# A change to a kernel

A Trainium2 kernel in raw Bass. Each change is traced through the code before it is run; then its result is given, and at the end why.

## The inputs

From the reference program:

~~~python
kernel_name = 'mk_xattn_seq_d2_seqx_r4_8b08bb'
~~~

The reference program's inputs, by name, type and shape:

~~~text
x: float32 [8, 112, 512]
ctx_2048: float32 [8, 375, 512]
mask_BxS2_bf1: bool [8, 375]
L0_xattn_ln1_w: float32 [512]
L0_xattn_ln1_b: float32 [512]
L0_xattn_q_w: float32 [512, 512]
L0_xattn_q_b: float32 [512]
L0_xattn_k_w: float32 [512, 512]
L0_xattn_k_b: float32 [512]
L0_xattn_v_w: float32 [512, 512]
L0_xattn_v_b: float32 [512]
L0_xattn_cproj_w: float32 [512, 512]
L0_xattn_cproj_b: float32 [512]
L0_xattn_ln2_w: float32 [512]
L0_xattn_ln2_b: float32 [512]
L0_xattn_fc_w: float32 [512, 2048]
L0_xattn_fc_b: float32 [2048]
L0_xattn_proj_w: float32 [2048, 512]
L0_xattn_proj_b: float32 [512]
L1_xattn_ln1_scale: float32 [512]
L1_xattn_ln1_offset: float32 [512]
L1_xattn_wq1: float32 [512, 2048]
L1_xattn_bq1: float32 [2048]
L1_xattn_wk1: float32 [512, 2048]
L1_xattn_bk1: float32 [2048]
L1_xattn_wv1: float32 [512, 2048]
L1_xattn_bv1: float32 [2048]
L1_xattn_wo1: float32 [2048, 512]
L1_xattn_bo1: float32 [512]
L1_xattn_bias_k1: float32 [1, 1, 16, 128]
L1_xattn_bias_v1: float32 [1, 1, 16, 128]
L1_xattn_ln2_scale: float32 [512]
L1_xattn_ln2_offset: float32 [512]
L1_xattn_wq2: float32 [512, 2048]
L1_xattn_bq2: float32 [2048]
L1_xattn_wk2: float32 [512, 2048]
L1_xattn_bk2: float32 [2048]
L1_xattn_wv2: float32 [512, 2048]
L1_xattn_bv2: float32 [2048]
L1_xattn_wo2: float32 [2048, 512]
L1_xattn_bo2: float32 [512]
L1_xattn_bias_k2: float32 [1, 1, 16, 128]
L1_xattn_bias_v2: float32 [1, 1, 16, 128]
L1_xattn_ln_mlp_scale: float32 [512]
L1_xattn_ln_mlp_offset: float32 [512]
L1_xattn_w_fc1: float32 [512, 2048]
L1_xattn_b_fc1: float32 [2048]
L1_xattn_w_fc2: float32 [2048, 512]
L1_xattn_b_fc2: float32 [512]
~~~

## The kernel

This version passes the check below. Parts that the changes do not touch are left out, as marked.

~~~python
from contextlib import ExitStack
import concourse.bass as bass
from concourse import mybir
F32 = mybir.dt.float32
F32R = mybir.dt.float32r
U8 = mybir.dt.uint8
ACT = mybir.ActivationFunctionType
ALU = mybir.AluOpType
AX_X = mybir.AxisListType.X
ds = bass.ds
P = 128
NB = 8
LQ = 112
LK = 375
KW = LK + 1
D = 512
DT = D // P
ROWS = NB * LQ
RT = ROWS // P
# ... lines 20 to 23 left out
NT = 4
# ... lines 25 to 39 left out
MLP_CHUNKS = [(0, 512), (512, 384)]
CHUNK_MAX = 512
HIDDEN = 4 * len(MLP_CHUNKS)
X_PARTS = [(0, 4), (4, RT)]
# ... lines 44 to 46 left out
        self.layer, self.sub = layer, sub
# ... lines 48 to 66 left out
class Place:
    def __init__(self, att, a, group, pair, parity, final=False):
        self.att, self.a, self.group, self.pair, self.parity = att, a, group, pair, parity
        self.b = 2 * pair + parity
        self.swap = isinstance(self.b, int) and self.b == NB - 1
        self.last_block = att.layer == 1 and isinstance(group, int) and group == GROUPS - 1
        self.first = NB * a + self.b
        self.final_pair = final
        self.final = final and self.swap
        blocks = a * GROUPS + group
        self.batch = att.batch0 + blocks * NB + self.b
        self.same_parity = att.batch0 // 2 + blocks * PAIRS + pair
        self.block = blocks
        self.tile = self.batch * NT
        self.unit = att.units_before(self.tile)
        self.stores = blocks * PAIRS + pair
        self.block_a = A_K0 if att.layer == 0 else A_L1 + 2 + PER_LAYER * a + group
        self.block_b = B_V0 if att.layer == 0 else B_L1 + 2 + PER_LAYER * a + group
    def next(self):
        if self.swap:
            return Place(self.att, self.a, self.group + 1, 0, 0)
        if self.parity:
            return Place(self.att, self.a, self.group, self.pair + 1, 0, self.final_pair)
        return Place(self.att, self.a, self.group, self.pair, 1, self.final_pair)
    def key(self, t):
        if t < NT:
            return self, t
        return None if self.final else (self.next(), t - NT)
    def after(self, batches):
        if batches == 0:
            return self
        return None if self.final else self.next().after(batches - 1)
    def split_column(self, t):
        return self.att.split_slots.get((self.b, t)) if isinstance(self.b, int) else None
    def split_columns_b(self, t):
        return self.att.split_slots_b.get((self.b, t), ()) if isinstance(self.b, int) else ()
    def column(self, kind, t):
        if self.att.layer == 0:
            return kind[0] + t
        return N_CB1 * self.a + kind[1] + NT * self.group + t
ATT0 = Attention(0, SUB0, 0, 0, 0)
ATT1 = Attention(1, 1, NB * NT, NB * NT * SUB0, NB)
def wait(eng, sem, value):
    if isinstance(value, int) and value <= 0:
        return
    eng.wait_ge(sem, value)
def build(nc, x_in, ctx_in, mask_in, blocks_a, blocks_b, vec_a, vec_b, value_rows, value_bias_rows, row_bias, eye, out):
    q_scr = nc.dram_tensor("q_scratch", [GROUPS, NB, P, NT * LQ], F32).ap()
    o_scr = nc.dram_tensor("o_scratch", [GROUPS, NB, P, NT * LQ], F32).ap()
    xv_scr = nc.dram_tensor("extra_value_scratch", [2, GROUPS, D], F32).ap()
    with ExitStack() as ctx:
# ... lines 118 to 121 left out
        ctx_raw = [sb(f"ctx_raw{i}", [P, DT * KW]) for i in range(2)]
# ... lines 123 to 131 left out
        w_raw = [sb(f"w_raw_{s}", [P, DT, D]) for s in "ab"]
        w = [[sb(f"w_{s}_{h}", [P, DT, D], F32R) for h in ("hi", "lo")] for s in "ab"]
        cs = [[sb(f"cs{i}_{h}", [P, DT * CHUNK_MAX], F32R) for h in ("hi", "lo")] for i in range(2)]
# ... lines 135 to 156 left out
        x_in_sem = [sem(f"x_in{i}") for i in range(2)]
# ... lines 158 to 160 left out
        w_in = [sem(f"w_in_{s}") for s in "ab"]
        w_hi = [sem(f"w_hi_{s}") for s in "ab"]
        w_lo = [sem(f"w_lo_{s}") for s in "ab"]
        ln_stat, ln_agg, ln_std, ln_rstd, ln_xhat, ln_turn, ln_act, ln_hi, ln_lo = (
            sem("ln_" + n) for n in ("stat", "agg", "std", "rstd", "xhat", "turn", "act", "hi", "lo"))
        bias_in, bias_add = sem("bias_in"), sem("bias_add")
        q_mm, q_act, q_hi, q_lo = (sem("q_" + n) for n in ("mm", "act", "hi", "lo"))
        q_out = [sem(f"q_out{i}") for i in range(4)]
        q_in = [sem(f"q_in{i}") for i in range(2)]
        cs_hi, cs_lo = sem("cs_hi"), sem("cs_lo")
        k_mm, k_hi, k_lo, k_extra = sem("k_mm"), sem("k_hi"), sem("k_lo"), sem("k_extra")
        v_mm, v_ev = sem("v_mm"), sem("v_ev")
# ... lines 173 to 186 left out
        def schedule(eng, ln, contexts, query, attend_first, attend, project, mlp):
# ... lines 188 to 197 left out
            with eng.Fori(0, 2) as a:
                ln(2 + a, 5 * RT + 4 * RT * a)
                contexts(ATT1, a)
                for half in range(GROUPS // 2):
                    for slot, first in ((0, A_L1), (1, B_L1)):
                        group = 2 * half + slot
                        query(1, a, group, slot, PER_LAYER * a + half + first, 1 + 4 * a + group,
# ... lines 205 to 216 left out
        def batches(eng, att, a, prologue, one_batch):
            def pair(group, p, final=False):
                for parity in range(2):
                    one_batch(Place(att, a, group, p, parity, final))
            prologue(Place(att, a, 0, 0, 0))
            if att.layer == 0:
# ... lines 223 to 234 left out
        def fill(place, t, j):
            kind, *part = FILL[t][j]
            if kind == KEY:
                tile = place.key(t + 2)
                return (KEY, (*tile, part)) if tile else (None, None)
            return (None, None) if place.final else (VALUE, (place.next(), *part))
        def value_parts(place, t):
            return ([], []) if place.final else place.att.value_parts[place.swap].get(t, ([], []))
        def mlp_block(m, fg):
            return (A_M0, A_M1)[m] + fg, (B_M0, B_M1)[m] + fg
        def has_pending(e):
            return not (isinstance(e, int) and e == 0)
        def pending(e):
            if isinstance(e, int) and e == 1:
                return 1, B_M0, RT
            return 1, B_L1 + PER_LAYER * (e - 2), 5 * RT + 4 * RT * (e - 2)
        def landing(c):
            return cs[c // 2][c % 2][:, 0:OUT_CHUNKS[c][1] * NT * LQ].bitcast(F32)
# ... lines 253 to 256 left out
        def split_place(part, c):
            b0, nb = OUT_CHUNKS[c]
            return act_t[part][:, :, b0 * LQ:(b0 + nb) * LQ].rearrange("p t (b r) -> p b t r", b=nb)
        def skip(*_, **__):
            return
# ... lines 262 to 268 stand in the diff
            return col_b if att.layer else col_a
        @block.sync
        def _(sp):
            def load_block(slot, n, columns=range(NT)):
                if not exists(slot, n):
                    return
                src = (blocks_a, blocks_b)[slot][ds(n, 1)].rearrange("o p (k n) -> (o p) k n", k=DT)
                for t in columns:
                    wait(sp, w_lo[slot], 4 * (n - 1) + t + 1)
                    part = slice(t * P, (t + 1) * P)
                    sp.dma_start(w_raw[slot][:, :, part], src[:, :, part]).then_inc(w_in[slot], 16)
            def ln(e, x0):
# ... lines 281 to 283 left out
                if isinstance(e, int) and e in (1, 4):
                    load_pending(e)
            def load_pending(e):
                slot, n, _ = pending(e)
                load_block(slot, n + 1)
            def load_context(place):
                wait(sp, cs_lo, DT * (place.batch - 1))
                sp.sem_inc(sp_waited, 1)
                sp.dma_start(ctx_raw[place.parity][:],
                             ctx_in[ds(place.b, 1)].rearrange("o p f -> (o p) f")).then_inc(ctx_in_sem[place.parity], 16)
            def contexts(att, a):
                if att.layer == 0:
                    load_block(0, 1)
                    return
                for parity in range(2):
                    load_context(Place(att, a, 0, 0, parity))
            def query(layer, a, group, slot, n, step, norm=None):
                for i in range(2 * NT):
                    t, half = i % NT, i // NT
                    sp.wait_ge(q_act, 8 * step + i + 1)
                    dst = q_scr[ds(group, 1), half * 4:half * 4 + 4, :, t * LQ:(t + 1) * LQ]
                    sp.dma_start(dst.rearrange("o b p r -> p (o b) r"), staged(i).rearrange("p (b r) -> p b r", b=NB // 2))\
# ... lines 306 to 311 stand in the diff
                wait(sp, s_mm, place.att.units_before(place.tile - NT))
                src = q_scr[ds(place.group, 1), ds(place.b, 1)].rearrange("g b p f -> (g b p) f")
                sp.dma_start(q[place.parity][1][:].bitcast(F32), src).then_inc(q_in[place.parity], 16)
            def load_extra_value(place, buf):
                wait(sp, av_mm, place.tile - NT * (1 - buf))
                src = xv_scr[ds(place.a, 1), ds(place.group, 1)].rearrange("a g f -> (a g) f")
                sp.dma_start(v[buf][LK - 256:LK - 255, 2, :], src).then_inc(xv_in[buf], 16)
            def attend_of(att, a):
                def prologue(place):
# ... lines 321 to 328 stand in the diff
                    after = None if place.final else place.next()
                    if after:
                        load_q(after)
                    if place.after(2):
                        load_context(place.after(2))
                    if att.layer == 0 and isinstance(place.b, int) and place.b == 0:
                        load_block(1, 1)
                    if place.swap:
                        if after:
                            load_extra_value(after, 0)
                        load_block(0, place.block_a + 2)
                        load_block(1, place.block_b + 2)
                    if att.layer == 0:
                        return
                    if place.last_block:
# ... lines 344 to 346 left out
                        wait(sp, first_in, 16 * place.first)
                        dst = act_t[1][:, :, ds(place.b * LQ, LQ)].bitcast(F32)
                        src = o_scr[0, ds(place.b, 1)].rearrange("b p (t r) -> (b p) t r", t=NT)
                        sp.sem_inc(sp_waited, 1)
                        sp.dma_start(dst, src).then_inc(first_in, 16)
                    sp.wait_ge(o_ev, NT * place.batch + NT)
                    dst = o_scr[ds(place.group, 1), ds(place.b, 1)].rearrange("g b p f -> (g b p) f")
                    sp.dma_start(dst, o[place.parity][:, 0:NT * LQ]).then_inc(o_out[place.parity], 16)
                    if place.swap and after:
                        load_extra_value(after, 1)
                batches(sp, att, a, prologue, one_batch)
            def project(layer, a, group, slot, n, step, x0, norm=None):
                for g in {0: (1, 2), 1: (3,)}.get(group, ()) if layer else ():
                    for i in range(2):
                        sp.wait_ge(o_out[i], 16 * PAIRS * GROUPS * (a + 1))
                    for c, (b0, nb) in enumerate(OUT_CHUNKS):
                        if g > 1:
                            sp.wait_ge(p_lo, 3 * (3 * a + g - 2) + c + 1)
                        src = o_scr[g, b0:b0 + nb].rearrange("b p f -> p b f")
                        sp.dma_start(landing(c).rearrange("p (b f) -> p b f", b=nb), src).then_inc(p_in[c], 16)
                if layer and group + 1 < GROUPS:
                    load_block(slot, n + 2)
            def mlp(m, fg, e, x0, norm=None, before=None):
                na, nb = mlp_block(m, fg)
                load_block(0, na + 2)
                if norm is None:
                    load_block(1, nb + 2)
                if isinstance(fg, int) and m == 1 and fg == 3:
                    for r in range(RT):
                        sp.wait_ge(x_add, x0 + r + 1)
                        sp.dma_start(out[r * P:(r + 1) * P, :], x[:, r, :]).then_inc(stored, 16)
                    sp.wait_ge(stored, 16 * RT)
            sp.dma_start(ident[:], eye).then_inc(vecs_in, 16)
            sp.dma_start(prob[0][0:N_CA, 0:P], vec_a).then_inc(vecs_in, 16)
# ... lines 381 to 396 stand in the diff
        def _(pool):
            def split_lo(slot, n, subs=range(NT)):
                if not exists(slot, n):
                    return
                for s in subs:
                    pool.wait_ge(w_hi[slot], 4 * n + s + 1)
                    part = slice(s * P, (s + 1) * P)
                    pool.tensor_tensor(w[slot][1][:, :, part], w_raw[slot][:, :, part], w[slot][0][:, :, part],
                                       ALU.subtract).then_inc(w_lo[slot], 1)
            def ln(e, x0):
# ... lines 407 to 412 stand in the diff
            def context_lo(place):
                pool.wait_ge(cs_hi, place.batch + 1)
                for c in range(DT):
                    part = slice(c * KW, (c + 1) * KW)
# ... lines 417 to 423 stand in the diff
                    for t in range(NT):
                        if t == 2 and place.after(2):
                            context_lo(place.after(2))
                        split_lo(1, place.block_b + 1, place.split_columns_b(t))
                batches(pool, ATT0, 0, skip, one_batch)
            def attend(a):
                def extra_key(place, t):
# ... lines 431 to 433 left out
                    pool.tensor_copy(k[t % 2][0][:, LK:KW], xk[0][:, ds(col, 1)])
                    pool.tensor_copy(k[t % 2][1][:, LK:KW], xk[1][:, ds(col, 1)]).then_inc(k_extra, 1)
# ... lines 436 to 438 left out
                def one_batch(place):
                    for t in range(NT):
# ... lines 441 to 443 left out
                        if t == 1 and place.after(2):
                            context_lo(place.after(2))
                        split_lo(1, place.block_b + 1, place.split_columns_b(t))
                batches(pool, ATT1, a, prologue, one_batch)
            def project(layer, a, group, slot, n, step, x0, norm=None):
                if layer and group + 1 < GROUPS:
                    split_lo(slot, n + 1)
            def mlp(m, fg, e, x0, norm=None, before=None):
                na, nb = mlp_block(m, fg)
# ... lines 453 to 458 stand in the diff
        @block.scalar
        def _(act):
            def split_hi(slot, n, subs, free):
                if not exists(slot, n) or not subs:
                    return
                act.wait_ge(w_in[slot], 16 * NT * (n + 1))
                for s in subs:
                    if free:
                        act.wait_ge(*free(s))
                    act.activation(w[slot][0][:, :, s * P:(s + 1) * P], w_raw[slot][:, :, s * P:(s + 1) * P],
                                   ACT.Identity).then_inc(w_hi[slot], 1)
            def deviation(e, r):
                act.wait_ge(ln_agg, RT * e + r + 1)
                act.sem_inc(act_waited, 1)
                act.activation(std[:, r:r + 1], mean_var[:, r, 1:2], ACT.Sqrt, bias=eps_column[:, 0:1]).then_inc(ln_std, 1)
            def scaled(e, r):
                act.wait_ge(ln_turn, RT * e + r + 1)
                wait(act, ln_lo, RT * e + r - 1)
                act.sem_inc(act_waited, 1)
                for c in range(DT):
                    last = act.activation(o[r % 2][:, c * P:(c + 1) * P], ps_t[r % 2][:, c * P:(c + 1) * P], ACT.Identity,
                                          bias=col_a[:, ds(C_LN + 8 * e + 4 + c, 1)],
                                          scale=col_a[:, ds(C_LN + 8 * e + c, 1)])
                last.then_inc(ln_act, 1)
            def split_pending(e, subs):
                slot, n, products = pending(e)
# ... lines 485 to 496 stand in the diff
                    t, half = i % NT, i // NT
                    col = (N_CB1 * a + C_BQ1 if layer else C_BQ0) + NT * group + t
                    act.wait_ge(q_mm, 8 * step + i + 1)
                    if norm is not None and staged_late(i):
                        act.wait_ge(ln_lo, RT * norm + RT)
                    wait(act, q_out[i % 4], 16 * (2 * step + half))
                    act.sem_inc(act_waited, 1)
                    act.activation(staged(i), ps_y[i % 4][:, 0:HALF], ACT.Identity, scale=scale,
# ... lines 505 to 515 stand in the diff
                n = KEY_TILES[i][1]
                act.wait_ge(v_mm, 3 * place.batch + i + 1)
                wait(act, av_mm, place.tile - NT)
                act.activation(v[place.parity][0:n, i, :], ps_v[0:n, :], ACT.Identity).then_inc(v_ev, 1)
            def split_q(place):
                act.wait_ge(q_in[place.parity], 16 * place.same_parity + 16)
                act.activation(q[place.parity][0][:], q[place.parity][1][:].bitcast(F32), ACT.Identity).then_inc(q_hi, 1)
            def attend_first():
                def key_hi(place, t):
                    tile = place.tile + t
                    act.wait_ge(k_mm, tile + 1)
                    wait(act, s_mm, ATT0.units_before(tile - 1))
                    act.sem_inc(act_waited, 1)
                    act.activation(k[t % 2][0][:], ps_k[:, 0:KW], ACT.Identity,
# ... lines 530 to 537 left out
                                   bias=max_neg[0:LQ, j:j + 1], scale=-1.0,
                                   accum_out=prob_sum[0:LQ, j:j + 1]).then_inc(s_exp, 1)
                def output_hi(place, t):
                    act.wait_ge(av_mm, place.tile + t + 1)
# ... lines 542 to 556 stand in the diff
                            turned(place, t, j)
                            if place.key(t + 1):
                                exp(*place.key(t + 1), j)
                            kind, part = fill(place, t, j)
                            if kind == KEY and part[2][1] == DT:
                                key_hi(*part[0:2])
                            if kind == VALUE and part[3] == DT:
                                value_out(*part[0:2])
                        output_hi(place, t)
                        if place.split_column(t) is not None:
                            split_hi(0, place.block_a + 1, [place.split_column(t)],
                                     lambda s: (k_mm, place.tile + NT * (1 - place.parity) + s + 1))
                        split_hi(1, place.block_b + 1, place.split_columns_b(t),
                                 lambda s: (v_mm, 3 * (place.batch + 1 - place.parity) + 3))
                        if t == 1 and not place.final:
                            split_q(place.next())
                batches(act, ATT0, 0, prologue, one_batch)
            def attend(a):
# ... lines 575 to 581 left out
                def value_ends(place, parts):
                    for i, _, end in parts:
                        if end == DT:
                            value_out(place.next(), i)
# ... lines 586 to 589 left out
                def exp(place, t):
# ... lines 591 to 593 left out
                    act.activation(prob[buf][0:LQ, 0:KW], ps_s[buf][0:LQ, 0:KW], ACT.Exp,
                                   bias=max_neg[0:LQ, buf:buf + 1],
                                   accum_out=prob_sum[0:LQ, buf:buf + 1]).then_inc(s_exp, 1)
                def output(place, t):
                    act.wait_ge(av_mm, place.tile + t + 1)
                    if t == 0:
                        wait(act, o_out[place.parity], 16 * place.stores)
                    act.sem_inc(act_waited, 1)
                    act.activation(o[place.parity][:, t * LQ:(t + 1) * LQ], ps_o[t % 2][:, 0:LQ],
                                   ACT.Identity, bias=col_b[:, ds(place.column((C_BV0, C_BV1), t), 1)])\
                        .then_inc(o_ev, 1)
                def first_outputs(place):
                    rows = ds(place.b * LQ, LQ)
                    act.wait_ge(first_in, 16 * place.first + 16)
# ... lines 608 to 610 left out
                def prologue(place):
                    key_hi(place, 0)
                    value_out(place, 0)
                    key_hi(place, 1)
                    value_out(place, 1)
                    split_q(place)
                    value_out(place, 2)
# ... lines 618 to 642 left out
            def project(layer, a, group, slot, n, step, x0, norm=None):
# ... lines 644 to 651 left out
                for r in range(RT if norm is not None else 0):
                    if r >= 2:
                        scaled(norm, r - 2)
                    deviation(norm, r)
            def mlp(m, fg, e, x0, norm=None, before=None):
                na, nb = mlp_block(m, fg)
                for c, (r0, nr) in enumerate(MLP_CHUNKS):
                    for f in range(4):
# ... lines 660 to 667 left out
                        for row in later_rows(before).get(f, ()) if c == 0 else ():
                            scaled(before, row)
                        if c == 0 and before is not None and f >= 2:
                            split_pending(before, (2 * f - 4, 2 * f - 3))
                for r in range(3 if norm is not None else 0):
                    deviation(norm, r)
                split_hi(0, na + 1, range(4), lambda s: (h_mm, HIDDEN * (4 * m + fg) + HIDDEN - 4 + s + 1))
                if norm is None:
                    split_hi(1, nb + 1, range(4), lambda s: (y_mm, x0 + RT))
                for r in range(3, RT if norm is not None else 0):
                    deviation(norm, r)
                    for row in TURNS_LATE[r]:
                        scaled(norm, row)
# ... lines 681 to 683 left out
        def _(dve):
            def split_lo(slot, n, subs):
                if not exists(slot, n):
                    return
                for s in subs:
                    dve.wait_ge(w_hi[slot], 4 * n + s + 1)
                    part = slice(s * P, (s + 1) * P)
                    dve.tensor_tensor(w[slot][1][:, :, part], w_raw[slot][:, :, part], w[slot][0][:, :, part],
                                      ALU.subtract).then_inc(w_lo[slot], 1)
# ... lines 693 to 698 left out
            def reciprocal_deviation(e, r):
                dve.wait_ge(ln_std, RT * e + r + 1)
                dve.reciprocal(rstd[:, r:r + 1], std[:, r:r + 1]).then_inc(ln_rstd, 1)
            def normalized(e, r):
                dve.wait_ge(ln_rstd, RT * e + r + 1)
                wait(dve, ln_turn, RT * e + r - 1)
                dve.tensor_scalar(xhat[r % 2][:], x[:, r, :], mean_var[:, r, 0:1], rstd[:, r:r + 1],
                                  ALU.subtract, ALU.mult).then_inc(ln_xhat, 1)
            def halves(e, r):
                z = o[r % 2][:].rearrange("p (k n) -> p k n", k=DT)
                dve.wait_ge(ln_act, RT * e + r + 1)
                dve.tensor_copy(act_t[0][:, :, r * P:(r + 1) * P], z).then_inc(ln_hi, 1)
                dve.wait_ge(ln_hi, RT * e + r + 1)
                dve.tensor_tensor(act_t[1][:, :, r * P:(r + 1) * P], z, act_t[0][:, :, r * P:(r + 1) * P],
# ... lines 713 to 735 stand in the diff
                for t in range(NT):
                    split_lo(slot, n + 1, [t])
# ... lines 738 to 747 stand in the diff
                dve.tensor_tensor(q[place.parity][1][:], q[place.parity][1][:].bitcast(F32), q[place.parity][0][:],
                                  ALU.subtract).then_inc(q_lo, 1)
            def normalize(unit, p, col, keys):
                dve.wait_ge(s_exp, unit + 1)
# ... lines 752 to 755 left out
            def attend_first():
                def key_lo(place, t):
                    dve.wait_ge(k_hi, place.tile + t + 1)
                    dve.scalar_tensor_tensor(out=k[t % 2][1][:], in0=ps_k[:, 0:KW], scalar=col_a[:, C_BK0 + t:C_BK0 + t + 1],
                                             in1=k[t % 2][0][:], op0=ALU.add, op1=ALU.subtract).then_inc(k_lo, 1)
                def mask_keys(place):
                    dve.tensor_scalar(key_add[:], mask_u8[:, ds(place.b * LK, LK)], -1.0, LARGEST,
                                      ALU.add, ALU.mult).then_inc(key_masked, 1)
                    dve.wait_ge(key_masked, place.batch + 1)
# ... lines 765 to 776 left out
                def output_lo(place, t):
                    rows = ds(place.b * LQ, LQ)
                    dve.wait_ge(o_ev, place.tile + t + 1)
                    dve.scalar_tensor_tensor(out=act_t[1][:, t, rows], in0=ps_o0[:, 0:LQ],
                                             scalar=col_a[:, C_BV0 + t:C_BV0 + t + 1], in1=act_t[0][:, t, rows],
                                             op0=ALU.add, op1=ALU.subtract).then_inc(o_lo, 1)
# ... lines 783 to 791 stand in the diff
                            normalized_0(place, 0, j - 1)
                    normalized_0(place, 0, SUB0 - 1)
                def one_batch(place):
                    for t in range(NT):
                        following = place.key(t + 1)
                        for j in range(SUB0):
# ... lines 798 to 801 left out
                            kind, part = fill(place, t, j)
                            if kind == KEY and part[2][1] == DT:
                                key_lo(*part[0:2])
                            if (t, j) == (2, 0) and place.after(2):
                                wait(dve, k_mm, place.after(2).tile - NT)
                                context_hi(place.after(2))
# ... lines 808 to 810 left out
                        if place.split_column(t) is not None:
                            split_lo(0, place.block_a + 1, [place.split_column(t)])
                        if t == 1 and not place.final:
                            split_q(place.next())
                batches(dve, ATT0, 0, prologue, one_batch)
            def attend(a):
                def key_lo(place, t):
                    dve.wait_ge(k_hi, place.tile + t + 1)
                    dve.scalar_tensor_tensor(out=k[t % 2][1][:, 0:LK], in0=ps_k[:, 0:LK],
                                             scalar=col_b[:, ds(place.column((C_BK0, C_BK1), t), 1)],
                                             in1=k[t % 2][0][:, 0:LK], op0=ALU.add, op1=ALU.subtract).then_inc(k_lo, 1)
                def maximum(place, t):
                    dve.wait_ge(s_mm, place.unit + t + 1)
                    dve.tensor_reduce(max_neg[0:LQ, t % 2:t % 2 + 1], ps_s[t % 2][0:LQ, 0:KW], AX_X, ALU.max,
                                      negate=True).then_inc(s_max, 1)
                def normalized_1(place, t):
                    normalize(place.unit + t, prob[t % 2], t % 2, KW)
                def first_outputs(place):
                    rows = ds(place.b * LQ, LQ)
                    dve.wait_ge(first_hi, place.first + 1)
                    dve.tensor_tensor(act_t[1][:, :, rows], act_t[1][:, :, rows].bitcast(F32), act_t[0][:, :, rows],
                                      ALU.subtract).then_inc(first_lo, 1)
                def prologue(place):
                    key_lo(place, 0)
                    key_lo(place, 1)
                    split_q(place)
# ... lines 837 to 841 left out
                def one_batch(place):
                    for t in range(NT):
# ... lines 844 to 848 left out
                        if place.split_column(t) is not None:
                            split_lo(0, place.block_a + 1, [place.split_column(t)])
# ... lines 851 to 879 left out
            def project(layer, a, group, slot, n, step, x0, norm=None):
                more = layer and group + 1 < GROUPS
                for r in range(RT):
# ... lines 883 to 886 left out
                    if more and r + 1 in CHUNK_FREE:
                        c = CHUNK_FREE.index(r + 1)
                        dve.wait_ge(p_hi, 3 * (3 * a + group) + c + 1)
                        dve.tensor_tensor(split_place(1, c), landing(c).rearrange("p (b t r) -> p b t r", t=NT, r=LQ),
                                          split_place(0, c), ALU.subtract).then_inc(p_lo, 1)
                if norm is not None:
                    norm_tail(norm, (RT - 2,))
            def mlp(m, fg, e, x0, norm=None, before=None):
                na, nb = mlp_block(m, fg)
                def hidden(c):
                    r0, nr = MLP_CHUNKS[c]
                    wait(dve, y_mm, x0)
                    for f in range(4):
# ... lines 900 to 904 left out
                        dve.tensor_tensor(lo, prob[f % 2][:, 0:nr], hi, ALU.subtract).then_inc(h_lo, 1)
                        if before is not None and (c, f) == (0, 0):
                            halves(before, RT - 1)
                def add_chunk(c):
                    r0, nr = MLP_CHUNKS[c]
                    for r in range(r0 // P, (r0 + nr) // P):
                        if norm is not None and r == 3:
                            for row in (0, 1):
                                reciprocal_deviation(norm, row)
                                normalized(norm, row)
                        if norm is not None and r > 2:
# ... lines 916 to 918 left out
                        if norm is not None:
# ... lines 920 to 926 left out
                if norm is not None:
# ... lines 928 to 944 left out
            dve.tensor_tensor(extra[1], by_layer[0][:, :, C_XK1:N_CB1], extra[0], ALU.subtract).then_inc(vec_split, 1)
            dve.wait_ge(vecs_in, 16 * 5)
            dve.tensor_tensor(key_add[0:32, 0:P], prob[0][0:32, 2 * P:3 * P], prob[0][0:32, 3 * P:4 * P],
                              ALU.subtract).then_inc(xv_diff, 1)
            schedule(dve, ln, contexts, query, attend_first, attend, project, mlp)
        @block.tensor
        def _(pe):
            def product(out, stationary, moving, first, last):
                (w_h, w_l), (m_h, m_l) = stationary, moving
                pe.matmul(out, w_h, m_h, start=first, stop=False)
                pe.matmul(out, w_h, m_l, start=False, stop=False)
                return pe.matmul(out, w_l, m_h, start=False, stop=last)
            def turn_row(e, r):
                pe.wait_ge(ln_xhat, RT * e + r + 1)
                wait(pe, ln_act, RT * e + r - 1)
                if isinstance(e, int) and e == 0:
                    pe.wait_ge(vec_ev, 4)
                for c in range(DT):
                    last = pe.transpose(ps_t[r % 2][:, c * P:(c + 1) * P], xhat[r % 2][:, c * P:(c + 1) * P], ident[:])
                last.then_inc(ln_turn, 1)
            def ln(e, x0):
# ... lines 966 to 971 stand in the diff
                    if t == 0 and norm is not None:
# ... lines 973 to 978 stand in the diff
                                       [act_t[s][:, c, half * HALF:(half + 1) * HALF] for s in range(2)],
                                       c == 0, c == DT - 1)
                    last.then_inc(q_mm, 1)
                    for row in later_rows(norm).get(i, ()):
                        turn_row(norm, row)
            def context_ready(place):
                pe.wait_ge(cs_hi, place.batch + 1)
                pe.wait_ge(cs_lo, DT * place.batch + DT)
            def key(place, t, part=(0, DT)):
                if part[0] == 0:
# ... lines 989 to 992 left out
                for c in range(*part):
                    last = product(ps_k[:, 0:KW],
                                   [w[0][s][:, c, t * P:(t + 1) * P] for s in range(2)],
                                   [cs[place.parity][s][:, c * KW:(c + 1) * KW] for s in range(2)],
                                   c == 0, c == DT - 1)
                if part[1] == DT:
                    last.then_inc(k_mm, 1)
            def value(place, i, start=0, end=DT):
                if start == 0:
                    if i == 0:
                        context_ready(place)
                        pe.wait_ge(w_lo[1], 4 * place.block_b + 4)
                    wait(pe, v_ev, 3 * place.batch + i)
                k0, n = KEY_TILES[i]
                for c in range(start, end):
                    last = product(ps_v[0:n, :],
                                   [cs[place.parity][s][:, c * KW + k0:c * KW + k0 + n] for s in range(2)],
                                   [w[1][s][:, c, :] for s in range(2)], c == 0, c == DT - 1)
                if end == DT:
                    last.then_inc(v_mm, 1)
            def attend_first():
                def score_quad(place, t):
                    pe.wait_ge(k_lo, place.tile + t + 1)
                    if t == 0:
                        pe.wait_ge(q_lo, place.batch + 1)
                    wait(pe, s_max, place.unit + SUB0 * t)
                    for i, (q_s, k_s) in enumerate(((0, 0), (0, 1), (1, 0))):
                        for j in range(SUB0):
                            rows = slice(HD0 * j, HD0 * (j + 1))
                            last = pe.matmul(ps_s0[j][0:LQ, 0:KW], q[place.parity][q_s][rows, t * LQ:(t + 1) * LQ],
# ... lines 1023 to 1025 left out
                def turn(place, t, j):
# ... lines 1027 to 1029 left out
                    for i, n in enumerate(ATT0.vals()):
# ... lines 1031 to 1033 left out
                def weighted(place, t):
                    if t == 0:
                        pe.wait_ge(v_ev, 3 * place.batch + 3)
                    wait(pe, o_lo, place.tile + t)
                    pe.wait_ge(t_ev, place.unit + SUB0 * (t + 1))
                    for i, n in enumerate(ATT0.vals()):
                        for j in range(SUB0):
                            rows = slice(HD0 * j, HD0 * (j + 1))
                            last = pe.matmul(ps_o0[rows, 0:LQ],
                                             v[place.parity][0:n, i, t * P + rows.start:t * P + rows.stop],
                                             prob_t[j][0:n, i * LQ:(i + 1) * LQ], start=(i == 0), stop=(i == 2))
# ... lines 1045 to 1057 stand in the diff
                            score_quad(*place.key(t + 1))
                        for j in range(SUB0):
                            turn(place, t, j)
                            kind, part = fill(place, t, j)
                            if kind == KEY:
                                key(*part)
                            if kind == VALUE:
                                value(*part)
                        weighted(place, t)
                batches(pe, ATT0, 0, prologue, one_batch)
            def attend(a):
                def scores(place, t):
# ... lines 1070 to 1072 left out
                    if t == 0:
                        pe.wait_ge(q_lo, place.batch + 1)
                    wait(pe, s_exp, unit - 1)
                    product(ps_s[buf][0:LQ, 0:KW], [q[place.parity][s][:, t * LQ:(t + 1) * LQ] for s in range(2)],
                            [k[buf][s][:] for s in range(2)], True, True).then_inc(s_mm, 1)
                def turn(place, t):
# ... lines 1079 to 1081 left out
                    for i, n in enumerate(ATT1.vals()):
# ... lines 1083 to 1085 left out
                def weighted(place, t):
                    if t == 0:
                        pe.wait_ge(v_ev, 3 * place.batch + 3)
                        pe.wait_ge(xv_in[place.parity], 16 * place.block + 16)
                    wait(pe, o_ev, NT * place.batch + t - 1)
                    pe.wait_ge(t_ev, place.unit + t + 1)
                    for i, n in enumerate(ATT1.vals()):
                        last = pe.matmul(ps_o[t % 2][:, 0:LQ], v[place.parity][0:n, i, t * P:(t + 1) * P],
                                         prob_t[t % 2][0:n, i * LQ:(i + 1) * LQ], start=(i == 0), stop=(i == 2))
                    last.then_inc(av_mm, 1)
                def prologue(place):
                    pe.wait_ge(q_act, 8 * (1 + 4 * (a + 1)) - 2)
                    key(place, 0)
                    value(place, 0)
                    key(place, 1)
                    value(place, 1)
                    pe.wait_ge(q_act, 8 * (1 + 4 * (a + 1)))
                    value(place, 2)
# ... lines 1104 to 1107 left out
                def one_batch(place):
                    for t in range(NT):
                        for part in value_parts(place, t)[0]:
                            value(place.next(), *part)
# ... lines 1112 to 1147 left out
            def mlp(m, fg, e, x0, norm=None, before=None):
                na, nb = mlp_block(m, fg)
                def up(c):
                    r0, nr = MLP_CHUNKS[c]
                    pe.wait_ge(ln_lo, RT * e + (r0 + nr) // P)
# ... lines 1153 to 1162 left out
                def down(c):
                    r0, nr = MLP_CHUNKS[c]
# ... lines 1165 to 1185 left out
def kernel(**inputs):
# ... lines 1187 to 1206 left out
    blocks_a, blocks_b = np.stack(a), np.stack(b)
# ... lines 1208 to 1233 left out
~~~

## The check

Each version is built for the chip and then run in the instruction-level simulator with its race detector on. The run must end, and the outputs must be finite and agree with the reference within bounds. A version can fail by a data race, a semaphore race, a deadlock, NaN or inf, wrong values, a read of memory that it has not written, or a refusal by the build. The simulator fills memory that was never written with NaN and refuses most reads of bytes that still belong to an earlier tile.

## Change 1, to the kernel above

~~~diff
--- before.py
+++ after.py
@@ -262,7 +262,7 @@
         def later_rows(norm):
             if norm is None:
                 return {}
-            return {0: (4, 5) if isinstance(norm, int) and norm == 0 else (5,), 1: (6,)}
+            return {0: (5,), 1: (6,)}
         def exists(slot, n):
             return not isinstance(n, int) or n < (N_A, N_B)[slot]
         def cols(att):
@@ -306,6 +306,10 @@
                         .then_inc(q_out[i % 4], 16)
                     if layer and norm is not None and i == 3:
                         load_pending(norm)
+                    if not layer and i == 6:
+                        for j in range(4):
+                            sp.wait_ge(q_out[j], 16)
+                        load_q(Place(ATT0, 0, 0, 0, 0))
                     if half:
                         load_block(slot, n + 2, [t])
             def load_q(place):
@@ -321,8 +325,8 @@
                     for i in range(4):
                         sp.wait_ge(q_out[i], 16 * 2 * (1 + 4 * (a + 1) if att.layer else 1))
                     sp.sem_inc(sp_waited, 1)
-                    load_q(place)
                     if att.layer == 1:
+                        load_q(place)
                         for buf in range(2):
                             load_extra_value(place, buf)
                 def one_batch(place):
@@ -381,16 +385,22 @@
             sp.dma_start(prob[0][:, P:2 * P], vec_b).then_inc(vecs_in, 16)
             sp.dma_start(prob[0][0:32, 2 * P:3 * P], value_rows).then_inc(vecs_in, 16)
             sp.dma_start(prob[0][0:32, 3 * P:4 * P], value_bias_rows).then_inc(vecs_in, 16)
-            for i, (r0, r1) in enumerate(X_PARTS):
+            def load_x(i):
+                r0, r1 = X_PARTS[i]
                 src = x_in[r0 * P:r1 * P, :].rearrange("(r p) d -> p r d", p=P)
                 sp.dma_start(x[:, r0:r1, :], src).then_inc(x_in_sem[i], 16)
+            def load_first_block(slot):
+                src = (blocks_a, blocks_b)[slot][0].rearrange("p (k n) -> p k n", k=DT)
+                for c in range(DT):
+                    sp.dma_start(w_raw[slot][:, c, :], src[:, c, :]).then_inc(w_in[slot], 16)
+            load_x(0)
+            load_context(Place(ATT0, 0, 0, 0, 0))
+            load_first_block(1)
+            load_x(1)
+            load_first_block(0)
+            load_context(Place(ATT0, 0, 0, 0, 1))
             sp.wait_ge(xv_diff, 1)
             sp.dma_start(xv_scr.rearrange("a g (t n) -> (a g t) n", n=P), key_add[0:32, 0:P]).then_inc(xv_out, 16)
-            sp.wait_ge(x_in_sem[1], 16)
-            load_block(0, 0)
-            for parity in range(2):
-                load_context(Place(ATT0, 0, 0, 0, parity))
-            load_block(1, 0)
             sp.dma_start(mask_u8[:], mask_in.partition_broadcast(LQ)).then_inc(mask_in_sem, 16)
             schedule(sp, ln, contexts, query, lambda: attend_of(ATT0, 0), lambda a: attend_of(ATT1, a), project, mlp)
         @block.gpsimd
@@ -407,6 +417,8 @@
                 pool.wait_ge(ln_lo, RT * e + RT)
                 if has_pending(e):
                     split_lo(*pending(e)[0:2])
+                if isinstance(e, int) and e == 0:
+                    context_lo(Place(ATT0, 0, 0, 0, 1))
                 pool.wait_ge(bias_in, 16 * e + 16)
                 for r in range(RT):
                     pool.tensor_tensor(x[:, r, :], x[:, r, :], bias_row[:], ALU.add).then_inc(bias_add, 1)
@@ -417,7 +429,7 @@
                     pool.tensor_tensor(cs[place.parity][1][:, part], ctx_raw[place.parity][:, part],
                                        cs[place.parity][0][:, part], ALU.subtract).then_inc(cs_lo, 1)
             def contexts(att, a):
-                for parity in range(2):
+                for parity in range(2 if att.layer else 0):
                     context_lo(Place(att, a, 0, 0, parity))
             def attend_first():
                 def one_batch(place):
@@ -453,6 +465,7 @@
                 split_lo(0, na + 1)
                 if norm is None:
                     split_lo(1, nb + 1)
+            split_lo(1, 0)
             split_lo(0, 0)
             pool.wait_ge(vec_split, 2)
             schedule(pool, ln, contexts, skip, attend_first, attend, project, mlp)
@@ -485,12 +498,22 @@
                 split_hi(slot, n, subs, lambda s: (y_mm, products))
             def ln(e, x0):
                 if isinstance(e, int) and e == 0:
-                    for r in range(RT):
-                        if 2 <= r < 6:
-                            scaled(0, r - 2)
-                        deviation(0, r)
-                        if r == 4:
-                            split_hi(0, 0, range(4), None)
+                    deviation(0, 0)
+                    deviation(0, 1)
+                    scaled(0, 0)
+                    deviation(0, 2)
+                    scaled(0, 1)
+                    split_hi(1, 0, range(4), None)
+                    deviation(0, 3)
+                    scaled(0, 2)
+                    scaled(0, 3)
+                    split_hi(0, 0, range(4), None)
+                    deviation(0, 4)
+                    value_out(Place(ATT0, 0, 0, 0, 0), 0)
+                    deviation(0, 5)
+                    value_out(Place(ATT0, 0, 0, 0, 0), 1)
+                    scaled(0, 4)
+                    deviation(0, 6)
             def query(layer, a, group, slot, n, step, norm=None):
                 scale = float((HD1 if layer else HD0) ** -0.5)
                 for i in range(2 * NT):
@@ -505,11 +528,8 @@
                                    bias=(col_b if layer else col_a)[:, ds(col, 1)]).then_inc(q_act, 1)
                     for row in later_rows(norm).get(i, ()):
                         scaled(norm, row)
-                    if norm is not None and i == 3:
-                        if layer:
-                            split_pending(norm, range(4))
-                        else:
-                            split_hi(1, 0, range(4), None)
+                    if norm is not None and layer and i == 3:
+                        split_pending(norm, range(4))
                     if half:
                         split_hi(slot, n + 1, [t], lambda s: (q_mm, 8 * step + NT + s + 1))
             def value_out(place, i):
@@ -542,15 +562,12 @@
                     act.activation(act_t[0][:, t, ds(place.b * LQ, LQ)], ps_o0[:, 0:LQ], ACT.Identity,
                                    bias=col_a[:, C_BV0 + t:C_BV0 + t + 1]).then_inc(o_ev, 1)
                 def prologue(place):
-                    value_out(place, 0)
+                    split_q(place)
                     key_hi(place, 0)
+                    value_out(place, 2)
                     key_hi(place, 1)
-                    value_out(place, 1)
-                    split_q(place)
                     for j in range(SUB0):
                         exp(place, 0, j)
-                        if j == 1:
-                            value_out(place, 2)
                 def one_batch(place):
                     for t in range(NT):
                         for j in range(SUB0):
@@ -713,23 +730,30 @@
                                   ALU.subtract).then_inc(ln_lo, 1)
             def ln(e, x0):
                 if isinstance(e, int) and e == 0:
+                    first = Place(ATT0, 0, 0, 0, 0)
                     for r in range(RT):
+                        if r:
+                            reciprocal_deviation(0, r - 1)
+                        if r == 4:
+                            normalized(0, 3)
                         for i, (r0, _) in enumerate(X_PARTS):
                             if r == r0:
                                 dve.wait_ge(x_in_sem[i], 16)
-                        if r:
-                            reciprocal_deviation(0, r - 1)
                         statistics(0, r)
-                        if r:
+                        if r and r != 4:
                             normalized(0, r - 1)
                         mean_variance(0, r)
-                        if 2 <= r < 6:
+                        if r == 2:
+                            context_hi(first)
+                        if r >= 2:
                             halves(0, r - 2)
+                        if r == 3:
+                            halves(0, 2)
+                            first_context_lo(first)
                     reciprocal_deviation(0, RT - 1)
                     normalized(0, RT - 1)
                     for r in (4, 5, 6):
                         halves(0, r)
-                    split_lo(1, 0, range(4))
                 elif not (isinstance(e, int) and e in (1, 4)):
                     halves(e, RT - 1)
             def query(layer, a, group, slot, n, step, norm=None):
@@ -738,10 +762,16 @@
             def context_hi(place):
                 dve.wait_ge(ctx_in_sem[place.parity], 16 * place.same_parity + 16)
                 dve.tensor_copy(cs[place.parity][0][:, 0:DT * KW], ctx_raw[place.parity][:]).then_inc(cs_hi, 1)
+            def first_context_lo(place):
+                dve.wait_ge(cs_hi, place.batch + 1)
+                for c in range(DT):
+                    part = slice(c * KW, (c + 1) * KW)
+                    dve.tensor_tensor(cs[place.parity][1][:, part], ctx_raw[place.parity][:, part],
+                                      cs[place.parity][0][:, part], ALU.subtract).then_inc(cs_lo, 1)
             def contexts(att, a):
                 if att.layer:
                     dve.wait_ge(y_mm, 5 * RT + 4 * RT * a)
-                for parity in range(2):
+                for parity in range(0 if att.layer else 1, 2):
                     context_hi(Place(att, a, 0, 0, parity))
             def split_q(place):
                 dve.wait_ge(q_hi, place.batch + 1)
@@ -783,9 +813,9 @@
                 def prologue(place):
                     dve.wait_ge(xv_out, 16)
                     dve.wait_ge(mask_in_sem, 16)
+                    split_q(place)
                     key_lo(place, 0)
                     key_lo(place, 1)
-                    split_q(place)
                     for j in range(SUB0):
                         masked_maximum(place, 0, j)
                         if j:
@@ -966,6 +996,9 @@
                 if isinstance(e, int) and e == 0:
                     for r in range(4):
                         turn_row(0, r)
+                    for i in range(2):
+                        value(Place(ATT0, 0, 0, 0, 0), i)
+                    turn_row(0, 4)
             def query(layer, a, group, slot, n, step, norm=None):
                 for i in range(2 * NT):
                     t, half = i % NT, i // NT
@@ -973,6 +1006,8 @@
                         pe.wait_ge(ln_lo, RT * norm + (RT if half else -(-HALF // P)))
                     pe.wait_ge(w_lo[slot], 4 * n + t + 1)
                     wait(pe, q_act, 8 * step + i - 3)
+                    if not layer and i == 1:
+                        pe.wait_ge(v_ev, 2)
                     for c in range(DT):
                         last = product(ps_y[i % 4][:, 0:HALF],
                                        [w[slot][s][:, c, t * P:(t + 1) * P] for s in range(2)],
@@ -1045,13 +1080,11 @@
                     last.then_inc(av_mm, 1)
                 def prologue(place):
                     pe.wait_ge(q_act, 8 - 2)
-                    value(place, 0)
                     key(place, 0)
+                    value(place, 2)
                     key(place, 1)
-                    value(place, 1)
                     pe.wait_ge(q_act, 8)
                     score_quad(place, 0)
-                    value(place, 2)
                 def one_batch(place):
                     for t in range(NT):
                         if place.key(t + 1):
~~~

### Trace

1. Diff in order.
 - `later_rows`: always rows 5 and 6; row 4 turns move into `ln`.
 - sp `query`: at `i == 6` in layer 0, waits on `q_out[0..3]` for 16, then `load_q` of batch 0. The sp prologue keeps `load_q` for layer 1 only.
 - sp start: x part 0, context 0, block b, x part 1, block a, context 1; first blocks go by `c` rather than by column.
 - pool: `context_lo` of batch 1 in `ln(0)`; none in layer 0's `contexts`; `split_lo(1, 0)` at the start.
 - act: new `ln(0)` order with `split_hi(1, 0)` and two `value_out`; prologue reordered.
 - dve: new `ln(0)` with `context_hi`, `first_context_lo` and new calls of `halves`; `contexts` does parity 1 only; `split_q` earlier.
 - pe: two `value` calls and `turn_row(0, 4)` in `ln(0)`; a `v_ev` wait at query `i == 1`; prologue reordered.

2. First loads. `load_first_block` issues four DMAs of +16 on `w_in[slot]`, total 64. The reader `split_hi` waits `16 * NT * (n + 1)` = 64 for n = 0, so all four chunks have landed. The next load into the slot waits `w_lo[slot]`, which follows `w_hi`, so it cannot help to meet that 64. `load_context` has wait values -4 and 0, both skipped. Closed.

3. Does the early `load_q` read `q_scr` before it is written? Batch 0 lies in half 0, written by i = 0..3 on `q_out[0..3]`. At i = 6, `q_out[3]` has only the increment of i = 3, and the activations of i = 4..6 each waited for 16 on their own semaphore. So 16 on all four means i = 0..3 have landed. The definition of `staged` is left out, so an overlap with `q[0][1]` cannot be judged.

4. Does the early `value` disturb a PSUM bank? Query `i == 1` now waits `v_ev` 2, before it writes `ps_y[1]`, so if `ps_v` shares that bank the two evacuations are past. `value` itself waits `cs_hi`, `cs_lo` 4 and `w_lo[1]` 4, and `value(.., 1)` waits `v_ev` 1. The prologue's `value(place, 2)` follows `q_act` 6. That closes as far as the printed lines go.

5. `cs_lo` order. DVE's `first_context_lo` makes 4, and pool's batch 1 makes 8. Pool's copy is behind `ln_lo` 7 and behind `cs_hi` 2, the latter from DVE's `contexts`, which comes after `first_context_lo` on the DVE queue. So batch 0's four increments come first.

6. DVE `ln(0)` by hand, counting `halves`, RT = 7.
 - r = 0, 1: none.
 - r = 2: `if r >= 2: halves(0, r - 2)` gives row 0.
 - r = 3: row 1, then `if r == 3: halves(0, 2)` gives row 2.
 - r = 4: `r - 2` is 2, so row 2 again.
 - r = 5: row 3.
 - r = 6: row 4.
 - After the loop, `for r in (4, 5, 6)`: row 4 again, then 5 and 6.
 The sequence is 0, 1, 2, 2, 3, 4, 4, 5, 6: nine calls. The old bound `2 <= r < 6` gave 0..3, then 4, 5, 6: seven. Each call adds one to `ln_hi` and one to `ln_lo`, so both end at 9, while every consumer counts by RT = 7.

7. Does the repetition hang? Row 2's second call waits `ln_act` 3, already met. Row 4 at r = 6 waits `ln_act` 5, from `scaled(0, 4)`. On ACT that stands after `deviation(0, 5)` (needs `mean_variance` of r = 5, done) and `value_out` 1 (needs PE's value 1). PE's `turn_row(0, 4)` needs xhat 5, from `normalized(0, 4)` at r = 5. All are available, and excess counts only loosen waits. No hang in `ln(0)`.

8. Is the second call for row 2 ordered within itself? `halves` does `tensor_copy(act_t[0][.. row ..], z).then_inc(ln_hi, 1)`, then `dve.wait_ge(ln_hi, RT * e + r + 1)`, then a `tensor_tensor` that reads `act_t[0]`. In the second row-2 call `ln_hi` is already 3, and the wait is for 3, so it passes before the new copy completes. The Trainium skill's VectorE page says the pipeline drain does not make a same-engine read after write safe and that a semaphore is needed. So the subtract reads bytes that the copy may still be writing. The same happens for row 3: `ln_hi` is 4 on entry, the wait is for 4, and these bytes have no earlier value of this layer.

9. Does the error reach another engine? PE's query at half 0 waits `ln_lo` for `-(-HALF // P)`; HALF is 4 x 112 = 448, so 4 rows. Four is now reached after rows 0, 1, 2, 2; row 3 (columns 384..447 of the moving operand) is not written yet. `turn_row(0, 4)` needs xhat 5, from `normalized(0, 4)`, which DVE issues before `halves(0, 3)` in r = 5. The `w_lo[0]` wait for block 0 concerns weights only. So nothing orders PE's read of `act_t[0]` and `act_t[1]` after row 3's writes.

10. Half 1 waits `ln_lo` 7, reached after rows 0, 1, 2, 2, 3, 4, 4. Rows 5 and 6 are still to be written by `halves(0, 5)` and `halves(0, 6)`, while the i = 4 matmuls read up to column 895. PE's `turn_row` of 5 and 6 at i = 0, 1 does not order these writes of `act_t`. Later layer norms inherit an offset of two on both semaphores, so `scaled(e, r)`, which waits `RT * e + r - 1`, may also overwrite `o[r % 2]` early.

11. Weighing. Loads, contexts and PSUM reuse hold on the printed lines. The duplicated `halves` calls leave a write and a dependent read unordered on DVE on every schedule, and weaken the `ln_lo` guards between DVE and PE. A stale or unwritten read could yield wrong values or NaN, but the unordered accesses come first and are independent of timing. No lock-up is forced. The forecast is a data race on `act_t`.

Verdict before the run: it fails with a data race (chance of passing: 4 in 100).

### Result

The version failed with a data race.

~~~text
RaceCondition: Single-core race (core 0)
READ(act_t_hi) without proper synchronization with prior op WRITE(act_t_hi) which is DVE instruction #40, but this READ is only synchronized with DVE instructions through #38.
Prior Instruction I-5880 : DVE TensorCopy wait:S[ln_act]>=3 out=[dt.float32r@act_t_hi_set+256:[[3584, 128], [896, 4], [1, 128]]] in=[dt.float32@o0_set:[[512, 128], [1, 512]]]  update:S[ln_hi]++1
Current Instruction I-5882 : DVE TensorTensor wait:S[ln_hi]>=3 out=[dt.float32r@act_t_lo_set+256:[[3584, 128], [896, 4], [1, 128]]] in=[dt.float32@o0_set:[[512, 128], [1, 512]], dt.float32r@act_t_hi_set+256:[[3584, 128], [896, 4], [1, 128]]] op=AluOpType.subtract  update:S[ln_lo]++1
~~~

## Trying a fix

Step 8 found this fault. I-5880 is row 2's repeated copy (offset 256, `ln_act` 3), DVE #40; I-5882 waits only for `ln_hi` 3, already met, hence synchronization only through #38. A repair must issue each of rows 0 to 6 once, including row 4.

~~~diff
--- before.py
+++ after.py
@@ -746,5 +746,5 @@
                         if r == 2:
                             context_hi(first)
-                        if r >= 2:
+                        if r in (2, 3, 5):
                             halves(0, r - 2)
                         if r == 3:
~~~

The calls become 0, 1, 2, 3, 4, 5, 6, so `ln_hi` and `ln_lo` again name rows and end at 7; PE's waits for 4 and 7 cover its columns. `scaled(0, 4)` needs `ln_lo` 3, reached at r = 3, so dropping the call at r = 6 blocks nothing. The risk is a hidden second fault: the early `load_q` against the left-out `staged`, or early `value` against shared PSUM banks. Neither is visible in the printed lines, so passing is more likely. Chance of passing: 84 in 100.

The patched version passed the check.

The pass confirms that one `halves` call per row is enough: `r in (2, 3, 5)`, the kept row-2 call at r = 3 and the closing loop give rows 0 to 6 once each. The patch cures the fault and undoes none of the change's early loads, early `value` calls or reordering. It does not prove the guarding of left-out `staged` or of the PSUM banks beyond this check, and the patched version was not run on a chip.

## Why change 1 failed

The deciding rule is that, with no explicit drain between the two, a DVE read of bytes that the DVE instruction just before it writes needs a semaphore wait that cannot be met before that write has completed. It stands on the Trainium skill's VectorE page, and the message enforces it. In the passing kernel each row was called once, so the count and the row agreed.

On a chip the named pair alone probably rereads equal bytes. The surplus count also passes row 3's wait before its first copy completes, and PE's `ln_lo` wait, so harm is likely; not run.

The trace in hindsight. The forecast was right, by the right cause. Steps 6 and 8 decided it, and both hold: the count of the calls and the wait that is met before the second row-2 copy.

Step 1 is false in "`contexts` does parity 1 only": `range(0 if att.layer else 1, 2)` does both parities in layer 1.

Steps 9 and 10, the loosened `ln_lo` waits on PE, are a further effect of the same cause that the message does not show; the patched version lacks it, since each row is called once. The pass also supports, in the simulator, what steps 2 to 5 found on the loads, `load_q` and the `cs_lo` order. Step 3 left `staged` open, and step 9 took HALF as 448 from a left-out line.

To carry over. When a row loop is reordered so that one row gets its own call, list the rows of every call in order and compare the count with the semaphore value each call waits for; a repeated row satisfies its own and later waits early.
